# A change to a kernel

A Trainium2 kernel in raw Bass. Each change is traced through the code before it is run; then its result is given, and at the end why.

## The inputs

From the reference program:

~~~python
kernel_name = 'mk_hybrid_d1_jaxref_r8_02cb15'
~~~

The reference program's inputs, by name, type and shape:

~~~text
L0_attn_a_x: float32 [2, 1024, 256]
L0_attn_a_w_qkv: float32 [256, 288]
L0_attn_a_b_qkv: float32 [288]
L0_attn_a_w_fc: float32 [256, 256]
L0_attn_a_b_fc: float32 [256]
L0_attn_b_Wq: float32 [256, 256]
L0_attn_b_Wk: float32 [256, 256]
L0_attn_b_Wv: float32 [256, 256]
L0_attn_b_Wo: float32 [256, 256]
L0_ffn_w12: float32 [8, 256, 256]
L0_ffn_w3: float32 [8, 256, 128]
L0_ffn_router_w: float32 [8, 256]
L0_ffn_expert_bias: float32 [8]
L0_ffn_sw1: float32 [1024, 256]
L0_ffn_sw2: float32 [1024, 256]
L0_ffn_sw3: float32 [256, 1024]
~~~

## The kernel

This version passes the check below. Parts that the changes do not touch are left out, as marked.

~~~python
from contextlib import ExitStack
import numpy as np
import concourse.bass as bass
from concourse import mybir
F32 = mybir.dt.float32
F32R = mybir.dt.float32r
BF16 = mybir.dt.bfloat16
U16 = mybir.dt.uint16
U32 = mybir.dt.uint32
ACT = mybir.ActivationFunctionType
ALU = mybir.AluOpType
AX = mybir.AxisListType
NB, N, E = 2, 1024, 256
H, D = 16, 16
P = 128
T = NB * N
TT = T // P
CH = 512
NCH = T // CH
TC = CH // P
KE = E // P
G = H // 4
STEPS = NB * G
QT = N // P
HALF = QT // 2
NEXP = 8
SHARED = 8
UNITS = SHARED + NEXP
FS = SHARED * NCH
RING = 4
SPAIRS = (2 * T // P + NEXP) // 2
SLOTS = 2 * SPAIRS * P
GBUFS = 8
PLACE = (3, 0, 1, 2)
RPAIRS = 4
POOL_EXPERTS = 6
LATE = 2 * SHARED - RING
ITEMS = [(u, 0) for u in range(3)] + [(u, 1) for u in range(3)] + [(u, c) for u in range(3, SHARED) for c in (0, 1)] + \
        [(u, c) for u in range(SHARED) for c in (2, 3)]
OPENING = 3
RANK_AT, FIND_AT = 6, 13
ROUTE_BEHIND = {3: (0,), 4: (1,), 5: (2,), 6: (4, 5), 7: (6,), 13: (7,), 14: (8,), 15: (9,)}
FIND_BEHIND = {8: (0, 1, 2), 9: (3,), 10: (4,), 11: (5,), 12: (6,), 13: (7,)}
FIND = 10
UNIT_IN_ROUTED = 4
EXPERT_BEHIND = {12: 6, 14: 7}
COMBINE_BEHIND = [{18: 3, 19: 3, 20: 3, 21: 1, 22: 3, 23: 3, 24: 1, 25: 1, 26: 1, 27: 3, 28: 3, 29: 3, 30: 3, 31: 1},
                  {**{e: 3 for e in range(18, 28)}, 28: 2}]
STATS_BEHIND = {21: 0, 24: 1}
NORMAL_BEHIND = {25: 0, 26: 1}
TURNED = {27: 0, 28: 1}
ROOTS_BEHIND = 18
WIDTH = 3 * E
ROUTE = 2 * TT + 32
EPS = 1e-5
NEG = -1e30
ROWS = 96
ALIBI = 6
GATES = 16
FAR = -32768.0
# ... lines 61 to 68 stand in the diff
        if qt >= HALF:
            units += [(qt, 0, j, 1, CH, False) for j in range(4)]
        width = P * (qt % HALF + 1)
        share = min(4, CH // width)
        units += [(qt, qt // HALF, j, share, width, True) for j in range(0, 4, share)]
    return units
SU = score_units()
NSU = len(SU) + 1
FIRST_HALF = sum(qt < HALF for qt, *_ in SU)
BY_KEYS = [(kt, part) for kt in range(QT) for part in range(kt // HALF, 2)]
BY_HALVES = sorted(BY_KEYS, key=lambda quad: (quad[1], quad[0]))
NQ = len(BY_KEYS)
PIECES = 4 * NQ
HALF_PIECES = 4 * HALF
def quads(s):
    return BY_HALVES if s == 0 else BY_KEYS
def last_of(s, part):
    return max(n for n, (_, a) in enumerate(quads(s)) if a == part)
def queries(s, q):
    kt, part = quads(s)[q]
    return max(CH * part, P * kt), CH * (part + 1)
def quarter(s, q):
    kt, part = quads(s)[q]
    if s == 0 and part:
        return kt % 2, 1 - kt // 2 % 2
    return kt % 2, part
def last_quad(S, q):
    own, former = ([n for n in range(NQ) if quarter(t % STEPS, n) == quarter(S % STEPS, q)] for t in (S, S - 1))
    at = own.index(q)
    if at:
        return NQ * S + own[at - 1]
    return NQ * (S - 1) + former[-1] if S else None
def unit_base(S):
    return NSU * S - len(range(0, S, STEPS))
def units_behind_pieces(l, lead):
    work = np.array([[queries(s, n // 4)[1] - queries(s, n // 4)[0] + P for n in range(PIECES)] for s in range(STEPS)], float)
    at = (np.arange(STEPS)[:, None] + np.cumsum(work, 1) / work.sum(1)[:, None]).flatten()
    cost = np.array([share * width + P for _, _, _, share, width, _ in SU] + [4 * CH], float)
    through = np.cumsum(cost) / cost.sum()
    behind = [[] for _ in at]
    left = range(BEFORE_PIECES[l], len(SU))
    for i, u in enumerate(left):
        behind[(SECOND_AT[l] - 1) * i // len(left)].append((0, u))
    behind[SECOND_AT[l]] += [(1, 0), (0, NSU - 1)]
    for i in range(AHEAD[l]):
        behind[SECOND_AT[l] + (HALF_PIECES - SECOND_AT[l]) * i // AHEAD[l]].append((1, 1 + i))
    n = HALF_PIECES
    for u in range(1 + AHEAD[l], NSU):
        t = at[SECOND_AT[l]] + (SECOND_BY - at[SECOND_AT[l]]) * (u - AHEAD[l]) / (NSU - 1 - AHEAD[l])
        while at[n] < t - 1e-9:
            n += 1
        behind[n].append((1, u))
    for s in range(2, STEPS):
        for u, t in enumerate(s - 1 - lead + through):
            while at[n] < t - 1e-9 or u > 1 and n < PIECES - 1:
                n += 1
            behind[n].append((s, u))
    return behind
BEFORE_PIECES = (20, 31)
SECOND_AT = (HALF_PIECES - 1, 9)
SECOND_BY = 0.98
AHEAD = (8, 8)
UNITS_BEHIND = [units_behind_pieces(l, 0.2) for l in range(2)]
FC_BEHIND = {10 + 3 * t: t for t in range(QT)}
PV_LAG = 2
PV_BEHIND = 1
INVERT_AT, DIVIDE_BEHIND = (6, 27), (2, 4)
QKV = [[("kv", 0), ("q", 0), ("q", 1)],
       [("q", 0), ("q", 1), ("k", 0), ("k", 1), ("v", 0), ("v", 1)]]
SPLIT = [3, 4]
PBUFS = 6
QKV_ORDER = [[(c, m) for c in range(NCH) for m in range(3)],
             [(c, m) for c in range(NCH) for m in range(6)]]
TURN_BEHIND = {(1, 3): 2, (1, 5): 3}
UNITS_BEHIND_GROUP = {(2, 0): (0, 2), (2, 1): (2, 4), (2, 2): (4, 6), (2, 3): (6, 9), (2, 4): (9, 11), (2, 5): (11, 13),
                      (3, 0): (13, 16), (3, 1): (16, 19), (3, 2): (19, 22), (3, 3): (22, 25), (3, 4): (25, 28), (3, 5): (28, 31)}
FIRST_BEHIND = (2, 5)
def qkv_index(l, c, m):
    return (l and NCH * len(QKV[0])) + QKV_ORDER[l].index((c, m))
PART_KINDS = [QKV[l][m][0] for l in range(2) for _ in range(NCH) for m in range(SPLIT[l])]
# ... lines 149 to 152 left out
def split_index(l, c, m):
    return (l and NCH * SPLIT[0]) + SPLIT[l] * c + m
# ... lines 155 to 171 left out
def program(nc, x, w_a, b_a, fc_a, b_fc, w_b, fc_b, w_units, router, ebias, iota, consts, slopes, krows, out):
# ... lines 173 to 184 left out
    with ExitStack() as ctx:
# ... lines 186 to 279 left out
        bank = [st_ps[0][:, 0:CH], st_ps[0][:, CH:N], st_ps[1][:, 0:CH], st_ps[1][:, CH:N],
                o_ps[:, 0:CH], o_ps[:, CH:N], su_ps[0][:, :], su_ps[1][:, :]]
# ... lines 282 to 300 left out
        high_done, rest_done, mid_done, parts_done = (sem(n) for n in ("high_done", "rest_done", "mid_done", "parts_done"))
# ... lines 302 to 304 left out
        keys_in = [sem("keys_in0"), sem("keys_in1")]
# ... lines 306 to 369 left out
        def batch_parts_out(l, b, n):
            return 16 * len(range(n, split_index(l, NCH // NB * (b + 1), 0), PBUFS))
        block = ctx.enter_context(nc.Block())
        @block.sync
        def _(sp):
# ... lines 375 to 388 left out
            def send_parts(l, c):
                for m in range(SPLIT[l]):
                    kind, mt = QKV[l][m]
                    n = split_index(l, c, m)
# ... lines 393 to 423 left out
            def load_half(l, half):
                for m in range(SPLIT[l]):
                    n = split_index(l, half, m)
# ... lines 427 to 557 left out
        def _(pool):
# ... lines 559 to 678 left out
            last_parts(0, split_index(1, 0, 0))
# ... lines 680 to 687 left out
            y = split_index(1, 0, 0)
# ... lines 689 to 692 left out
            last_parts(y + 4, split_index(1, NCH, 0))
# ... lines 694 to 697 left out
        def _(pe):
# ... lines 699 to 701 left out
                    pe.wait_ge(h_done, FS - 5 + c)
                if p % 2 and c == 3:
                    pe.wait_ge(h_done, FS * (p // 2) + 2)
                for k in range(KE):
                    out_b, before = tr_bank(p, c, k)
                    if before is not None:
                        pe.wait_ge(xtl_done, KE * NCH * p + before + 1)
                    for t in range(TC):
                        last = pe.transpose(out_b[:, P * t:P * t + P], normal_rows(p, c)[:, t, P * k:P * k + P], ident)
                    last.then_inc(tr_done, 1)
            def qkv_group(l, c, m):
                kind, mt = QKV[l][m]
                tok = slice(CH * c, CH * c + CH)
                n = qkv_index(l, c, m)
                out_b = qkv_bank(n)
                if l and n >= qkv_index(1, 0, 3):
                    taken_c, taken_m = QKV_ORDER[1][n - qkv_index(1, 0, 0) - 3]
                    if taken_m < SPLIT[1]:
                        pe.wait_ge(rest_done, split_index(1, taken_c, taken_m) + 1)
                    else:
                        pe.wait_ge(values_taken, value_index(taken_c, taken_m) + 1)
                if l == 0:
                    wait(pe, rest_done, n - 3)
                    if n >= 4 and (n - 4) % 3 == 0:
                        pe.wait_ge(vc_done, (n - 4) // 3 + 1)
                if kind == "v":
                    for t in range(2):
                        tt = TC * c + 2 * mt + t
                        ts = slice(P * tt, P * tt + P)
                        last = split_product(pe, out_b[:, E * t:E * t + E], [
                            (xt_h[:, k, ts], xt_l[:, k, ts], wp_h[:, k, 2 * E:], wp_l[:, k, 2 * E:]) for k in range(KE)])
                else:
                    col = P * (m if l == 0 else {"q": 0, "k": 2}[kind] + mt)
                    last = split_product(pe, out_b, [
                        (wp_h[:, k, col:col + P], wp_l[:, k, col:col + P], xt_h[:, k, tok], xt_l[:, k, tok])
                        for k in range(KE)])
                last.then_inc(qkv_done, 1)
            def qkv_a():
                transpose_chunk(0, 0)
                for c in range(NCH):
                    if c == 0:
                        pe.wait_ge(w_split, 2)
                    pe.wait_ge(xtl_done, KE * (c + 1))
                    qkv_group(0, c, 0)
                    if c + 1 < NCH:
                        transpose_chunk(0, c + 1)
                    qkv_group(0, c, 1)
                    qkv_group(0, c, 2)
                    n = qkv_index(0, c, 0)
                    pe.wait_ge(kv_copied, c + 1)
                    pe.wait_ge(rest_done, split_index(0, c, 0) + 1)
                    for t in range(TC):
                        last = pe.transpose(bank[4 + n % 4][:, 32 * t:32 * t + 32],
                                            yb[0:32, c % 2, P * t:P * t + P], ident[0:32, 0:32])
                    last.then_inc(vt_done, 1)
            def qkv_b():
                pe.wait_ge(w_split, 6)
                pe.wait_ge(h_done, FS)
                for c, m in QKV_ORDER[1]:
                    if c >= 2 and m == 0:
                        pe.wait_ge(xtl_done, KE * (2 * NCH + c + 1))
                    qkv_group(1, c, m)
                    if (c, m) in TURN_BEHIND:
                        transpose_chunk(2, TURN_BEHIND[c, m])
                    for u in range(*UNITS_BEHIND_GROUP.get((c, m), (0, 0))):
                        query_major(1, 0, u)
                    if (c, m) == FIRST_BEHIND:
                        transpose_half(1, 0)
            def key_stack(l, s):
                return (lambda j: ks[:, s // G, 0, :]) if l == 0 else (lambda j: ks[:, s % SBANKS, j, :])
            def query_major(l, s, u):
                qt, half, j0, share, width, diagonal = SU[u]
                n = unit_base(step_no(l, s)) + u
                if s and u == 0:
                    pe.wait_ge(stk_in[s % SBANKS], stk_count(l, s))
                    if l == 0 and s == G:
                        pe.wait_ge(keys_in[1], 16 * (len(GROUPS) + 1))
                if s == 0 and u in (0, FIRST_HALF):
                    pe.wait_ge(half_in[u // FIRST_HALF], 16 * (2 * len(GROUPS) * (l + 1) + l))
                if s == 0 and u == 0:
# ... lines 782 to 789 stand in the diff
                for a in range(share):
                    c0 = a * width
                    last = pe.matmul(out_b[:, c0:c0 + width], query_columns(s, slice(0, rows), j0 + a, P * qt, P * qt + P),
                                     key_stack(l, s)(j0 + a)[0:rows, CH * half:CH * half + width],
                                     start=True, stop=not diagonal)
                    if diagonal:
                        last = pe.matmul(out_b[:, c0 + width - P:c0 + width], identb, mask_q, start=False, stop=True)
                last.then_inc(su_ready, 1)
            def transpose_half(l, half):
                S = step_no(l, 0)
                if half:
                    pe.wait_ge(mc_done, S + 1)
                else:
                    pe.wait_ge(su_used, unit_base(S) + FIRST_HALF)
                if l == 0 and half == 0:
                    pe.wait_ge(vc_done, NCH)
                if l and half == 0:
                    pe.wait_ge(xtl_done, KE * (2 * NCH + NCH))
                pe.transpose(bank[4 + half][0:16, 0:P], mab[:, 1, half, :, :].rearrange("p j t -> p (j t)"), ident).then_inc(turned_half, 1)
            def transpose_maxima(l, s):
                S = step_no(l, s)
                n = unit_base(S) + NSU - 1
                pe.wait_ge(mc_done, S + 1)
                pe.wait_ge(su_used, n - len(SU_BANKS) + 1)
                pe.transpose(bank[SU_BANKS[n % len(SU_BANKS)]][0:32, 0:P], mc[:, S % 2, :, :].rearrange("p j t -> p (j t)"), ident).then_inc(su_ready, 1)
            def key_major(l, s, q, j):
                n = PIECES * step_no(l, s) + 4 * q + j
                if s == 0 and q == 0 and j == 0:
                    pe.wait_ge(first_in, 16 * 3 * (l + 1))
                if j == 0 and q == 0 and gated_step(l, s):
                    pe.wait_ge(gates_in, 32)
                if j == 0 and q == (0 if s else HALF):
                    pe.wait_ge(max_in[s % SBANKS], max_count(l, s))
                wait(pe, p_ready, n - len(KM_BANKS) + 1)
                rows = ROWS + l * ALIBI + 3 + gated_step(l, s) * GATES
                kt, part = quads(s)[q]
                lo, hi = queries(s, q)
                diagonal = lo == P * kt and not masks_after(l, s)
                last = pe.matmul(bank[KM_BANKS[n % len(KM_BANKS)]][:, lo - CH * part:hi - CH * part], key_stack(l, s)(j)[0:rows, P * kt:P * kt + P],
                                 query_columns(s, slice(0, rows), j, lo, hi), start=True, stop=not diagonal)
                if diagonal:
                    last = pe.matmul(bank[KM_BANKS[n % len(KM_BANKS)]][:, lo - CH * part:lo - CH * part + P], identb, mask_k, start=False, stop=True)
                last.then_inc(st_ready, 1)
            def values(l, s, q):
                S = step_no(l, s)
                b, g = divmod(s, G)
                kt, part = quads(s)[q]
                if kt == 0:
                    wait(pe, ou_done, 2 * S - 1 + part)
                lo, hi = queries(s, q)
                if lo == P * kt and masks_after(l, s):
                    pe.wait_ge(masked, QT * mask_turn(l, s) + kt + 1)
                pe.wait_ge(p_ready, PIECES * S + 4 * q + 4)
                for j in range(4):
                    last = pe.matmul(o_ps[32 * j:32 * j + 32, lo:hi], vp[:, QT * b + kt, 4 * g + j if l else 4 * (g % 2), :],
                                     exponentials(s, q, lo, hi)[:, j, :], start=kt == 0,
                                     stop=kt == (QT if part else HALF) - 1)
                last.then_inc(pv_done, 1)
            def attention(l):
                if l == 0:
                    for u in range(BEFORE_PIECES[0]):
                        query_major(0, 0, u)
                        if u == FIRST_HALF + 1:
                            transpose_half(0, 0)
                else:
                    pe.wait_ge(rest_done, split_index(1, NCH - 1, SPLIT[1]))
                    pe.wait_ge(values_taken, value_index(NCH, 4))
                for n in range(PIECES * STEPS):
                    s, piece = divmod(n, PIECES)
                    q, j = divmod(piece, 4)
                    if n in (HALF_PIECES, PIECES):
                        for early in range(n // 4 - PV_LAG, n // 4):
                            values(l, 0, early)
                    key_major(l, s, q, j)
                    if j == PV_BEHIND and n // 4 >= PV_LAG and n // 4 not in [*range(HALF, HALF + PV_LAG), *range(NQ, NQ + PV_LAG)]:
                        values(l, *divmod(n // 4 - PV_LAG, NQ))
                    for ahead, u in UNITS_BEHIND[l][n]:
                        if u < len(SU):
                            query_major(l, ahead, u)
                        elif ahead:
# ... lines 870 to 1081 left out
        def _(act):
# ... lines 1083 to 1087 left out
            def qkv(l):
# ... lines 1089 to 1091 left out
                for c, m in QKV_ORDER[l]:
# ... lines 1093 to 1106 left out
                    else:
                        y = split_index(l, c, m)
# ... lines 1109 to 1123 left out
            def middle(y):
                act.wait_ge(rest_done, y + 1)
# ... lines 1126 to 1140 left out
            def attention(l):
# ... lines 1142 to 1145 left out
                for s in range(STEPS):
                    S = step_no(l, s)
                    for n in range(PIECES):
# ... lines 1149 to 1155 left out
                        act.activation(exponentials(s, q, lo, hi)[:, j, :], bank[KM_BANKS[i % len(KM_BANKS)]][:, lo - CH * part:hi - CH * part], ACT.Exp,
# ... lines 1157 to 1270 left out
        def _(dve):
# ... lines 1272 to 1298 left out
            def split(l, c, m):
                y = split_index(l, c, m)
# ... lines 1301 to 1305 left out
                if l == 0:
                    dve.scalar_tensor_tensor(yr[:, y % 2, :], src, bias_a[:, m:m + 1], high, ALU.add, ALU.subtract).then_inc(rest_done, 1)
                else:
                    dve.tensor_tensor(yr[:, y % 2, :], src, high, ALU.subtract).then_inc(rest_done, 1)
# ... lines 1310 to 1381 left out
            def maximum(l, s, u):
# ... lines 1383 to 1392 left out
                dve.tensor_reduce(to, bank[SU_BANKS[n % len(SU_BANKS)]][:, 0:share * width].rearrange("p (j k) -> p j k", j=share),
# ... lines 1394 to 1410 left out
            def maxima_parts(l, s):
# ... lines 1412 to 1417 left out
                negative_parts(bank[SU_BANKS[n % len(SU_BANKS)]][0:32, 0:P], slice(0, 32), a, su_used, n + 1, maxima_count(l, s, 0))
# ... lines 1419 to 1791 left out
~~~

## The check

Each version is built for the chip and then run in the instruction-level simulator with its race detector on. The run must end, and the outputs must be finite and agree with the reference within bounds. A version can fail by a data race, a semaphore race, a deadlock, NaN or inf, wrong values, a read of memory that it has not written, or a refusal by the build. The simulator fills memory that was never written with NaN and refuses most reads of bytes that still belong to an earlier tile. The race detector takes semaphore waits and drains, with what follows from them, as order. Queue order serves between TensorE's matmuls and transposes, except in the row-tile case below; on another engine it does not order a compute instruction's write after an earlier compute instruction's read, whatever the distance. It also counts as data races, when nothing orders them, two engines on one PSUM bank and 32-partition quadrant, reads included; two matmuls from different row tiles of one tiling mode into one bank and quadrant; and two Pool instructions in which different Q7 cores both read or both write the same 16 partitions, the cores being counted from each operand's start partition. A wait on an engine's compute instruction covers its earlier compute instructions. Most reads of SBUF or PSUM bytes last written under another tensor's name are refused, padding included.

## Change 1, to the kernel above

~~~diff
--- before.py
+++ after.py
@@ -61,8 +61,8 @@
 GROUPS = [(0, 3), (3, 2), (5, 1)]
 LOAD_BEHIND = [1, 9, 17]
 SBANKS = 3
-KM_BANKS = (0, 1, 2)
-SU_BANKS = (3, 6, 7)
+KM_BANKS = (0, 1, 2, 3)
+SU_BANKS = (6, 7)
 def score_units():
     units = []
     for qt in range(QT):
@@ -782,8 +782,8 @@
                     pe.wait_ge(keys_in[0], 16 * (l + 1))
                     if l:
                         pe.wait_ge(xtl_done, KE * (2 * NCH + NCH))
-                if l == 0 and s == 0 and u in (1, 2):
-                    pe.wait_ge(rest_done, split_index(0, NCH - 1, u) + 1)
+                if l == 0 and s == 0 and u in (0, 1):
+                    pe.wait_ge(rest_done, split_index(0, NCH - 1, u + 1) + 1)
                 out_b = bank[SU_BANKS[n % len(SU_BANKS)]]
                 wait(pe, su_used, n - len(SU_BANKS) + 1)
                 rows = ROWS + l * ALIBI
~~~

### Trace

1. The diff, in order.
 - `KM_BANKS` goes from (0,1,2) to (0,1,2,3). It is used by `key_major` on PE and the exponential on ACT, paced by `st_ready` and `p_ready`.
 - `SU_BANKS` goes from (3,6,7) to (6,7). It is used by `query_major`, `transpose_maxima`, `maximum` and `maxima_parts`, paced by `su_ready` and `su_used`.
 - The layer 0, step 0 guard moves from u in (1,2), target `split_index(0, NCH-1, u)+1`, to u in (0,1), target `split_index(0, NCH-1, u+1)+1`.

2. Sizes: SU has 11 units for qt 0..3 (1+2+4+4) and 16+11 for qt 4..7, so 38; NSU=39 and FIRST_HALF=11. BY_KEYS has 12 quads, so PIECES=48 and STEPS=8.

3. Do the layer 0 score units meet unread qkv data? The turn writes `bank[4 + n % 4]` with n the group index, and `wait(pe, rest_done, n - 3)` fits four banks, 4 to 7. The last chunk has n=9,10,11 in banks 5,6,7. Unit 0 now writes bank 6, whose subtraction is split 10; the guard asks for `split_index(0,3,1)+1`=11. Unit 1 writes bank 7 and waits for 12. Unit 2 returns to bank 6 with `su_used` at least 1. The moved guard matches the moved banks. These splits depend on groups already issued, so no visible cycle comes from waiting one unit earlier.

4. Does the KM ring stay consistent? Piece n writes bank n%4 after `wait(pe, p_ready, n - len(KM_BANKS) + 1)`. Piece 3 writes bank 3 with target 0. Piece 4 writes bank 0 and asks for 1, the exponential of piece 0. Piece 195 uses bank 3 and asks for 192, covering piece 191, also bank 3. Piece 383 asks for 380. ACT indexes `bank[KM_BANKS[i % len(KM_BANKS)]]`, so both sides move together. The diagonal mask matmul writes the same bank by the same name. The ring holds.

5. Who used bank 3 before piece 3? The old unit 0 wrote bank 3 in layer 0 with no extra guard, earlier in PE order. PE has also passed `xtl_done, KE * (c + 1)` for all four chunks. `tr_bank` is left out, but the first touch of bank 3 now comes later on the same queue, so every wait preceding the old one still precedes it.

6. SU ring: unit n waits for `su_used` at least n-1, so unit n-2 has been read. Steps start at 0, 38, 77 and, for layer 1, 39*8-1=311. Unit 38 of the stream uses bank 6 and asks for 37, unit 36's read. Unit 311 uses bank 7 and asks for 310, unit 309's. DVE's printed reads also take `n % len(SU_BANKS)`. Data safety closes.

7. Can the smaller lead deadlock at a half turn? After u=12 comes `transpose_half(0, 0)`. Unit 12 asks for 11, just units 0 to 10. Even a DVE that takes the turned half before maximum 11 can reach that count. In layer 1, `(2, 5): (11, 13)` precedes `transpose_half(1, 0)`, the same bound. No cycle here.

8. Can it deadlock at the step turn? `at[46]` = 1-256/24576 = 0.9896 is the first at or above 0.98, so piece 46 carries (1,38), (2,0), (2,1), and the others start at piece 47. Unit (2,1) now needs the turned maxima of step 1 read. Formerly (2,2), behind piece 47, was first to need that. A cycle would need DVE to wait for piece 47 or later before `maxima_parts(1)`; DVE's attention order is left out, and nothing printed shows such a wait. The same limit applies to three-unit batches such as `(2, 3): (6, 9)`: unit 8 needs unit 6 read before the next group issues. This remains a possibility, not a finding.

9. Bank 3 around layer 1: `attention(1)` first waits for all subtractions and values, and unit 0 has waited for `xtl_done, KE * (2 * NCH + NCH)`. Piece 387 writes bank 3 after `p_ready` 384. The guard in `qkv_group` spans three groups; `qkv_bank` is left out. Three or four KM banks under that guard would both hold.

10. After layer 0, bank 3 ends with ACT reading piece 383. `values(0,7,11)` waits for `p_ready` 48*7+44+4=384, so later PE writes follow that read. Products under `FC_BEHIND` run amid pieces, and their bank choice is left out; a literal bank 3 there would collide, but no printed line has one.

11. Weighing: the riskiest new accesses are units 0 and 1 into banks 6 and 7, closed by `split_index(0, NCH - 1, u + 1) + 1`, and bank 3 in the KM ring, closed by the `p_ready` wait. Remaining risks are a hidden literal use of bank 3 (race) and DVE order under the two-deep ring (deadlock). The forecast is a pass.

Verdict before the run: it passes the check (chance of passing: 69 in 100).

### Result

The version passed the check.

## Why change 1 passed

A near version failed with a data race:

~~~text
PsumBankConflict: PSUM bank conflict (core 0): PE WRITE(su_ps0) and the earlier Activation READ(su_ps0) both use PSUM bank 6, partitions 0-31, and nothing orders them: the earlier instruction is Activation instruction #36 and engine PE is only synchronized with Activation instructions through #34.
Prior Instruction I-12282 : ACT Activation wait:S[parts_out4]>=16 out=[dt.bfloat16@hml_56_set+7168:[[9216, 128], [1, 512]]] in=[dt.float32@su_ps0_set:[[512, 128], [1, 512]], dt.float32@bias_a_set+1:[[3, 128], [1, 1]], 1, 0] func=ActivationFunctionType.Identity  update:S[high_done]++1
[cut]
~~~

From that version to this one:

~~~diff
--- before.py
+++ after.py
@@ -783,6 +783,6 @@
                     if l:
                         pe.wait_ge(xtl_done, KE * (2 * NCH + NCH))
-                if l == 0 and s == 0 and u in (1, 2):
-                    pe.wait_ge(rest_done, split_index(0, NCH - 1, u) + 1)
+                if l == 0 and s == 0 and u in (0, 1):
+                    pe.wait_ge(rest_done, split_index(0, NCH - 1, u + 1) + 1)
                 out_b = bank[SU_BANKS[n % len(SU_BANKS)]]
                 wait(pe, su_used, n - len(SU_BANKS) + 1)
~~~

The easiest place to break was the first score products of layer 0, which write banks still holding the last projection groups. Chunk 3 has groups 9, 10 and 11; by `bank[4 + n % 4]` these sit in banks 5, 6 and 7. With `SU_BANKS = (6, 7)`, unit 0 writes bank 6 and unit 1 bank 7. The last wait in `qkv_a` gives only `rest_done` 10, which covers group 9. The new guard `split_index(0, NCH - 1, u + 1) + 1` asks for 11 and then 12, the subtractions of groups 10 and 11. Those wait for `high_done` before they use `high`, so they come after the ACT reads.

The near version kept `u in (1, 2)`, so unit 0 had no such wait. Its message names a PE write and an ACT read of `su_ps0`, bank 6. The read takes `bias_a_set+1` and updates `high_done`, which fits m = 1, group 10. By the same count its unit 1 asked for 11 where bank 7 needs 12 (not run as a separate fault). In the original, unit 0 wrote bank 3 and units 1 and 2 wrote banks 6 and 7, so `(1, 2)` fitted.

The deciding rule, no two engines unordered on one bank and quadrant, is in the check, the message and the Trainium skill's PSUM page. Within both rings, the wait for a bank's earlier read is taken from `len(KM_BANKS)` and `len(SU_BANKS)`.

On a chip. No chip run of this version is shown, and a pass in the simulator leaves that open.

The trace in hindsight. The forecast was right. Step 3 decided it: group 10 in bank 6 needs `rest_done` 11, group 11 in bank 7 needs 12, and the near version's message confirms the first of these. The recounts agree: 38 units, 48 pieces, step bases 38, 77 and 311, `at[46]` 0.9896, and `su_used` 77 for unit (2,1). Steps 3, 5, 9 and 10 leaned on the left-out `qkv_bank`, `tr_bank` and output products, and step 8 on the left-out DVE order. The pass settles, in the simulator, both remaining doubts: no unordered use of bank 3 and no deadlock from the two-deep score ring.

To carry over. When a PSUM bank moves from one ring to another, recompute which index of the shifted ring first lands on each bank still held by the previous phase. Then check that any hand-written guard names that index and the reader of that bank.
